# Reordering of the per-tile schedule on the tensor, vector and scalar engines, with split gram and product steps and an earlier wait on the ids load

A Trainium2 kernel in raw Bass, reviewed for correctness before it was run.

## The reference

~~~python
import numpy as np
import jax
import jax.numpy as jnp
def _softmax(x, axis=-1):
    return jax.nn.softmax(x, axis=axis)
def _gelu(x):
    return jax.nn.gelu(x, approximate=True)
def _silu(x):
    return jax.nn.silu(x)
def _sigmoid(x):
    return jax.nn.sigmoid(x)
def _layernorm(x, axis=-1, eps=1e-05):
    m = jnp.mean(x, axis=axis, keepdims=True)
    v = jnp.var(x, axis=axis, keepdims=True)
    return (x - m) / jnp.sqrt(v + eps)
def _scatter_add(tgt, idx, src, axis=0):
    return tgt.at[idx].add(src)
def _segment_sum(src, seg, n):
    return jax.ops.segment_sum(src, seg, n)
kernel_name = 'mk_dlrm_tower_d1_rec_r8_d074cc'
def setup_inputs(seed: int=0):
    np.random.seed(seed)
    _w = jnp.asarray
    def _rec_inputs():
        import jax
        import jax.numpy as jnp
        _tk = jax.random.key(seed)
        ids = jnp.stack([jax.random.randint(jax.random.fold_in(_tk, 200 + f), (512,), 0, v, jnp.int32) for f, v in enumerate([125000, 12500, 1250, 1000, 1000, 1000, 12500, 1000, 1000, 1250, 1000, 12500, 1250, 1250, 12500, 12500, 1250, 1250, 12500, 12500, 1000, 1250, 12500, 1250, 1000, 1000])], axis=1)
        tbl_0 = 0.05 * jax.random.normal(jax.random.fold_in(_tk, 500 + 0), (125000, 128), jnp.float32)
        tbl_1 = 0.05 * jax.random.normal(jax.random.fold_in(_tk, 500 + 1), (12500, 128), jnp.float32)
        tbl_2 = 0.05 * jax.random.normal(jax.random.fold_in(_tk, 500 + 2), (1250, 128), jnp.float32)
        tbl_3 = 0.05 * jax.random.normal(jax.random.fold_in(_tk, 500 + 3), (1000, 128), jnp.float32)
        tbl_4 = 0.05 * jax.random.normal(jax.random.fold_in(_tk, 500 + 4), (1000, 128), jnp.float32)
        tbl_5 = 0.05 * jax.random.normal(jax.random.fold_in(_tk, 500 + 5), (1000, 128), jnp.float32)
        tbl_6 = 0.05 * jax.random.normal(jax.random.fold_in(_tk, 500 + 6), (12500, 128), jnp.float32)
        tbl_7 = 0.05 * jax.random.normal(jax.random.fold_in(_tk, 500 + 7), (1000, 128), jnp.float32)
        tbl_8 = 0.05 * jax.random.normal(jax.random.fold_in(_tk, 500 + 8), (1000, 128), jnp.float32)
        tbl_9 = 0.05 * jax.random.normal(jax.random.fold_in(_tk, 500 + 9), (1250, 128), jnp.float32)
        tbl_10 = 0.05 * jax.random.normal(jax.random.fold_in(_tk, 500 + 10), (1000, 128), jnp.float32)
        tbl_11 = 0.05 * jax.random.normal(jax.random.fold_in(_tk, 500 + 11), (12500, 128), jnp.float32)
        tbl_12 = 0.05 * jax.random.normal(jax.random.fold_in(_tk, 500 + 12), (1250, 128), jnp.float32)
        tbl_13 = 0.05 * jax.random.normal(jax.random.fold_in(_tk, 500 + 13), (1250, 128), jnp.float32)
        tbl_14 = 0.05 * jax.random.normal(jax.random.fold_in(_tk, 500 + 14), (12500, 128), jnp.float32)
        tbl_15 = 0.05 * jax.random.normal(jax.random.fold_in(_tk, 500 + 15), (12500, 128), jnp.float32)
        tbl_16 = 0.05 * jax.random.normal(jax.random.fold_in(_tk, 500 + 16), (1250, 128), jnp.float32)
        tbl_17 = 0.05 * jax.random.normal(jax.random.fold_in(_tk, 500 + 17), (1250, 128), jnp.float32)
        tbl_18 = 0.05 * jax.random.normal(jax.random.fold_in(_tk, 500 + 18), (12500, 128), jnp.float32)
        tbl_19 = 0.05 * jax.random.normal(jax.random.fold_in(_tk, 500 + 19), (12500, 128), jnp.float32)
        tbl_20 = 0.05 * jax.random.normal(jax.random.fold_in(_tk, 500 + 20), (1000, 128), jnp.float32)
        tbl_21 = 0.05 * jax.random.normal(jax.random.fold_in(_tk, 500 + 21), (1250, 128), jnp.float32)
        tbl_22 = 0.05 * jax.random.normal(jax.random.fold_in(_tk, 500 + 22), (12500, 128), jnp.float32)
        tbl_23 = 0.05 * jax.random.normal(jax.random.fold_in(_tk, 500 + 23), (1250, 128), jnp.float32)
        tbl_24 = 0.05 * jax.random.normal(jax.random.fold_in(_tk, 500 + 24), (1000, 128), jnp.float32)
        tbl_25 = 0.05 * jax.random.normal(jax.random.fold_in(_tk, 500 + 25), (1000, 128), jnp.float32)
        _rk = jax.random.fold_in(_tk, 7)
        r_bottom_output = -0.000520686 + 1.00062 * jax.random.normal(jax.random.fold_in(_rk, 101), (512, 128), jnp.float32)
        W_top1 = 0.0456912 * jax.random.normal(jax.random.fold_in(_tk, 801), (479, 512), jnp.float32)
        W_top2 = 0.0441942 * jax.random.normal(jax.random.fold_in(_tk, 802), (512, 256), jnp.float32)
        W_top3 = 0.0625 * jax.random.normal(jax.random.fold_in(_tk, 803), (256, 1), jnp.float32)
        b_top1 = jnp.zeros((512,), jnp.float32)
        b_top2 = jnp.zeros((256,), jnp.float32)
        return (r_bottom_output, ids, tbl_0, tbl_1, tbl_2, tbl_3, tbl_4, tbl_5, tbl_6, tbl_7, tbl_8, tbl_9, tbl_10, tbl_11, tbl_12, tbl_13, tbl_14, tbl_15, tbl_16, tbl_17, tbl_18, tbl_19, tbl_20, tbl_21, tbl_22, tbl_23, tbl_24, tbl_25, W_top1, b_top1, W_top2, b_top2, W_top3)
    r_bottom_output, ids, tbl_0, tbl_1, tbl_2, tbl_3, tbl_4, tbl_5, tbl_6, tbl_7, tbl_8, tbl_9, tbl_10, tbl_11, tbl_12, tbl_13, tbl_14, tbl_15, tbl_16, tbl_17, tbl_18, tbl_19, tbl_20, tbl_21, tbl_22, tbl_23, tbl_24, tbl_25, W_top1, b_top1, W_top2, b_top2, W_top3 = _rec_inputs()
    def _L0_rec_setup():
        import jax, jax.numpy as jnp
        import numpy as np
        NUM_FEATURES = 27
        _TRIU_I, _TRIU_J = np.triu_indices(NUM_FEATURES, k=1)
        key = jax.random.key(seed)
        k1, k2 = jax.random.split(key)
        bottom_output = jax.random.normal(k1, (2048, 128), dtype=jnp.float32)
        embeddings = jax.random.normal(k2, (2048, 26, 128), dtype=jnp.float32)
        return {'bottom_output': bottom_output, 'embeddings': embeddings}
    _L0_rec_all = _L0_rec_setup()
    _L0_rec_in = {k: v for k, v in _L0_rec_all.items() if k in ()}
    del _L0_rec_all
    return {'r_bottom_output': r_bottom_output, 'ids': ids, 'tbl_0': tbl_0, 'tbl_1': tbl_1, 'tbl_2': tbl_2, 'tbl_3': tbl_3, 'tbl_4': tbl_4, 'tbl_5': tbl_5, 'tbl_6': tbl_6, 'tbl_7': tbl_7, 'tbl_8': tbl_8, 'tbl_9': tbl_9, 'tbl_10': tbl_10, 'tbl_11': tbl_11, 'tbl_12': tbl_12, 'tbl_13': tbl_13, 'tbl_14': tbl_14, 'tbl_15': tbl_15, 'tbl_16': tbl_16, 'tbl_17': tbl_17, 'tbl_18': tbl_18, 'tbl_19': tbl_19, 'tbl_20': tbl_20, 'tbl_21': tbl_21, 'tbl_22': tbl_22, 'tbl_23': tbl_23, 'tbl_24': tbl_24, 'tbl_25': tbl_25, 'W_top1': W_top1, 'b_top1': b_top1, 'W_top2': W_top2, 'b_top2': b_top2, 'W_top3': W_top3}
def reference(r_bottom_output, ids, tbl_0, tbl_1, tbl_2, tbl_3, tbl_4, tbl_5, tbl_6, tbl_7, tbl_8, tbl_9, tbl_10, tbl_11, tbl_12, tbl_13, tbl_14, tbl_15, tbl_16, tbl_17, tbl_18, tbl_19, tbl_20, tbl_21, tbl_22, tbl_23, tbl_24, tbl_25, W_top1, b_top1, W_top2, b_top2, W_top3):
    import jax
    import jax.numpy as jnp
    def _L0_rec_ref(bottom_output, embeddings):
        import jax, jax.numpy as jnp
        import numpy as np
        NUM_FEATURES = 27
        _TRIU_I, _TRIU_J = np.triu_indices(NUM_FEATURES, k=1)
        all_emb = jnp.concatenate([bottom_output[:, None, :], embeddings], axis=1)
        gram = jnp.einsum('bfd,bgd->bfg', all_emb, all_emb)
        return gram[:, _TRIU_I, _TRIU_J]
    e = jnp.stack([tbl_0[ids[:, 0]], tbl_1[ids[:, 1]], tbl_2[ids[:, 2]], tbl_3[ids[:, 3]], tbl_4[ids[:, 4]], tbl_5[ids[:, 5]], tbl_6[ids[:, 6]], tbl_7[ids[:, 7]], tbl_8[ids[:, 8]], tbl_9[ids[:, 9]], tbl_10[ids[:, 10]], tbl_11[ids[:, 11]], tbl_12[ids[:, 12]], tbl_13[ids[:, 13]], tbl_14[ids[:, 14]], tbl_15[ids[:, 15]], tbl_16[ids[:, 16]], tbl_17[ids[:, 17]], tbl_18[ids[:, 18]], tbl_19[ids[:, 19]], tbl_20[ids[:, 20]], tbl_21[ids[:, 21]], tbl_22[ids[:, 22]], tbl_23[ids[:, 23]], tbl_24[ids[:, 24]], tbl_25[ids[:, 25]]], axis=1)
    z = _L0_rec_ref(r_bottom_output, e)
    z = z.reshape(z.shape[0], -1)
    h = jnp.concatenate([z, r_bottom_output], axis=1)
    h = jnp.maximum(h @ W_top1 + b_top1, 0.0)
    h = jnp.maximum(h @ W_top2 + b_top2, 0.0)
    y = h @ W_top3
    return y
_drawn_inputs = setup_inputs
def setup_inputs(seed=0):
    import zlib
    import numpy as np
    out = dict(_drawn_inputs(seed))
    spreads = {'b_top1': (0.0, 0.1), 'b_top2': (0.0, 0.1)}
    factors = {}
    for name, (base, spread) in spreads.items():
        noise = np.random.default_rng([zlib.crc32(name.encode()), seed]).standard_normal(out[name].shape)
        drawn = base * np.exp(spread * noise) if base else spread * noise
        out[name] = jnp.asarray(drawn.astype(out[name].dtype))
    for name, factor in factors.items():
        out[name] = (out[name] * factor).astype(out[name].dtype)
    return out
~~~

## The kernel before

This version passed the check below.

~~~python
import concourse.bass as bass
from concourse import mybir
from contextlib import ExitStack
B = 512
D = 128
TABLES = 26
FEATURES = TABLES + 1
TILES = B // 128
LAST = TILES - 1
GROUPS = 32
BANK_GROUPS = GROUPS // 2
ROWS = COLS = FEATURES - 1
KTILES = 4
FIRST = FEATURES - 4 * KTILES
TURNS = [(range(FIRST + 4 * j, FIRST + 4 * j + 4), FIRST + 3 + 4 * j, j, 0) for j in range(4)] + [
    (range(7, 11), 10, 0, 14),
    (range(3, 7), 6, 1, 18),
    (range(1, 3), 2, 2, 22)]
SECOND_TURN = {j: n for n, (_, _, j, row) in enumerate(TURNS) if row}
BIAS_QUADRANT, BIAS_ROW = 3, 31
N1, N2 = 512, 256
K2 = N1 // 128
LOOKED_UP = [3, 4, 5, 7, 8, 10, 20, 24, 25]
LOOKED = len(LOOKED_UP)
VOCAB = 1000
VP = 125
VP_MAIN = VP // 16 * 16
VK = VOCAB // VP
FIRST_CHUNKS = 2
RING = 3
HOT_RING = 14
CHUNKS = KTILES + 1 + 2
CHUNK_RING = 2 * RING
SLOT_TABLE = [None] + LOOKED_UP + [f for f in range(TABLES) if f not in LOOKED_UP]
def dve_tiles(i):
    return VK - 1 - i % 2
def act_tiles_before(i):
    return i * VK - sum(dve_tiles(j) for j in range(i))
BANKS = [range(g, min(g + 4, FEATURES)) for g in range(LOOKED + 1, FEATURES, 4)]
def tower(nc, bottom, ids, hot_ids, tables, w1, w2, b2, w3, out):
    fp32, fp32r, i32 = mybir.dt.float32, mybir.dt.float32r, mybir.dt.int32
    ALU, ACT = mybir.AluOpType, mybir.ActivationFunctionType
    ctx = ExitStack()
    with ctx:
        def sb(name, shape, dt=fp32):
            return ctx.enter_context(nc.sbuf_tensor(name, shape, dt))
        def pb(name, shape):
            return ctx.enter_context(nc.psum_tensor(name, shape, fp32))
        def sem(name):
            return ctx.enter_context(nc.semaphore(name))
        idx = sb("idx", [128, TILES * TABLES], i32)
        hot = sb("hot", [128, RING, B], i32)
        row0 = sb("row0", [VP, 1], i32)
        row0f = sb("row0f", [VP, 1])
        minus_k = sb("minus_k", [VP, 2])
        tab = sb("tab", [128, RING, VK, D])
        tab_hi = sb("tab_hi", [VP, 2, VK, D], fp32r)
        tab_lo = sb("tab_lo", [VP, 2, VK, D], fp32r)
        square = sb("square", [VP, B])
        onehot = sb("onehot", [VP, HOT_RING, B], fp32r)
        bot = sb("bot", [128, TILES, D])
        emb = sb("emb", [128, 2, TABLES - LOOKED, D])
        embT_flat = sb("embT", [128, TILES * 128 * FEATURES + 8])
        embT = embT_flat[:, 0:TILES * 128 * FEATURES].rearrange("d (t p f) -> d t p f", p=128, f=FEATURES)
        bot_hi = sb("bot_hi", [128, TILES, 128], fp32r)
        bot_lo = sb("bot_lo", [128, TILES, 128], fp32r)
        sel = sb("sel", [128, len(TURNS), 4, 32])
        rows = sb("rows", [128, 2, COLS, GROUPS])
        prod_hi = sb("prod_hi", [128, KTILES, 128], fp32r)
        prod_lo = sb("prod_lo", [128, KTILES, 128], fp32r)
        w_hi = sb("w_hi", [128, CHUNKS, N1], fp32r)
        w_lo = sb("w_lo", [128, CHUNKS, N1], fp32r)
        b2s = sb("b2s", [1, N2])
        w3s = sb("w3s", [128, N2])
        b2_hi = sb("b2_hi", [1, N2], fp32r)
        b2_lo = sb("b2_lo", [1, N2], fp32r)
        ones = sb("ones", [128, 128])
        ones_r = sb("ones_r", [1, 128], fp32r)
        ident = sb("ident", [128, 128])
        h1 = sb("h1", [128, N1])
        h1T_hi = sb("h1T_hi", [128, K2, 128], fp32r)
        h1T_lo = sb("h1T_lo", [128, K2, 128], fp32r)
        h2w = sb("h2w", [128, N2])
        y = sb("y", [128, TILES])
        pT = [pb(f"pT{i}", [128, 512]) for i in range(2)]
        pG = [pb(f"pG{i}", [128, 2, 512]) for i in range(2)]
        pH1 = pb("pH1", [128, N1])
        pH2 = pb("pH2", [128, N2])
        s_ids = sem("s_ids")
        s_hotids = [sem(f"s_hotids{i}") for i in range(LOOKED)]
        s_tab = [sem(f"s_tab{i}") for i in range(LOOKED)]
        s_tab0_rest = sem("s_tab0_rest")
        s_bot = sem("s_bot")
        s_w = [sem(f"s_w{c}") for c in range(CHUNKS)]
        s_small = sem("s_small")
        s_b2 = sem("s_b2")
        s_ident0 = sem("s_ident0")
        s_ident = sem("s_ident")
        s_row0 = sem("s_row0")
        s_row0f = sem("s_row0f")
        s_rel = sem("s_rel")
        s_ones = sem("s_ones")
        s_pad = sem("s_pad")
        s_sel0 = sem("s_sel0")
        s_sel = sem("s_sel")
        s_prod1 = sem("s_prod1")
        s_row = [[sem(f"s_row{t}_{k}") for k in range(len(BANKS))] for t in range(TILES)]
        s_tabhi = sem("s_tabhi")
        s_tablo = sem("s_tablo")
        s_hotv = sem("s_hotv")
        s_sq = sem("s_sq")
        s_hota = sem("s_hota")
        s_look = sem("s_look")
        s_lookc = sem("s_lookc")
        s_bank = sem("s_bank")
        s_bankv = sem("s_bankv")
        s_banka = sem("s_banka")
        s_bothi = sem("s_bothi")
        s_botlo = sem("s_botlo")
        s_whi = sem("s_whi")
        s_wlo = sem("s_wlo")
        s_gram = sem("s_gram")
        s_rowsa = sem("s_rowsa")
        s_rowsv = sem("s_rowsv")
        s_turn = sem("s_turn")
        s_phi = sem("s_phi")
        s_plo = sem("s_plo")
        s_l1 = sem("s_l1")
        s_h1 = sem("s_h1")
        s_h1p = sem("s_h1p")
        s_h1hi = sem("s_h1hi")
        s_h1lo = sem("s_h1lo")
        s_l2 = sem("s_l2")
        s_y = sem("s_y")
        s_out = sem("s_out")
        block = ctx.enter_context(nc.Block())
        w1_hi, w1_lo = w_hi[:, 0:KTILES + 1, :], w_lo[:, 0:KTILES + 1, :]
        w2_hi, w2_lo = (w[:, KTILES + 1:, :].rearrange("p c (k n) -> p (c k) n", n=N2) for w in (w_hi, w_lo))
        def bank_slots(t, i):
            slots = BANKS[i]
            return embT[:, t, :, slots[0]:slots[-1] + 1].rearrange("d p f -> d f p")
        def bank(t, i):
            return pT[(t * len(BANKS) + i) % 2][:, 0:128 * len(BANKS[i])].rearrange(
                "d (f p) -> d f p", p=128)
        def hot_rows(i, k):
            return onehot[:, (i * VK + k) % HOT_RING, :]
        def wait_hot_free(engine, i, k):
            if i * VK + k >= HOT_RING:
                engine.wait_ge(s_look, i * VK + k - HOT_RING + 1)
        def chunk(c):
            table = (LOOKED + (c % CHUNK_RING) // 2) % RING
            return tab[:, table, VK // 2 * (c % 2):VK // 2 * (c % 2 + 1), :].rearrange("p k d -> p (k d)")
        def even(t, i):
            return (t * len(BANKS) + i) % 2 == 0
        def gram_blocks(t):
            return pG[t % 2][:, :, 0:BANK_GROUPS * COLS].rearrange("p b (i c) -> p b i c", c=COLS)
        def h1_turned(t, half):
            return pG[t % 2][:, half, 0:256].rearrange("p (k b) -> p k b", b=128)
        def products(t):
            return pG[t % 2][:, 0, :].rearrange("r (k p) -> r k p", p=128)
        def copy_rows(copy, t, half):
            return copy(rows[:, t % 2, :, BANK_GROUPS * half:BANK_GROUPS * (half + 1)],
                        gram_blocks(t)[:, half, :, :].rearrange("r i c -> r c i"))
        def h1_parts(t):
            if t < LAST:
                return [(pH1[:, :], slice(0, N1))]
            return [(pH1[:, 0:N1 // 2], slice(0, N1 // 2)), (pT[1][:, 0:N1 // 2], slice(N1 // 2, N1))]
        @block.sync
        def _(sp):
            def load_table(i, p0, p1, k0, k1, loaded):
                sp.dma_start(tab[p0:p1, i % RING, k0:k1, :], tables[LOOKED_UP[i]].rearrange(
                    "(p k) d -> p k d", k=VK)[p0:p1, k0:k1, :]).then_inc(loaded, 16)
            def load_lookup(i):
                if i >= RING:
                    sp.wait_ge(s_look, (i - RING + 1) * VK)
                sp.dma_start(hot[:, i % RING, :], hot_ids[i:i + 1, :].broadcast_to([128, B])).then_inc(s_hotids[i], 16)
                load_table(i, 0, VP_MAIN, 0, VK, s_tab[i])
                load_table(i, VP_MAIN, VP, 0, VK, s_tab[i])
            def load_weights(c):
                if c < CHUNK_RING:
                    sp.wait_ge(s_look, (LOOKED - RING + c // 2 + 1) * VK)
                else:
                    sp.wait_ge(s_wlo, c - CHUNK_RING + 1)
                if c <= KTILES:
                    dst, src = chunk(c), w1[:, c, :]
                else:
                    dst = chunk(c).rearrange("p (k n) -> p k n", n=N2)
                    src = w2.rearrange("(k p) n -> p k n", p=128)[:, 2 * (c - KTILES - 1):2 * (c - KTILES), :]
                sp.dma_start(dst, src).then_inc(s_w[c], 16)
            sp.dma_start(idx[:, :], ids.rearrange("(p t) f -> p (t f)", t=TILES)).then_inc(s_ids, 16)
            load_table(0, 0, VP_MAIN, 0, VK // 2, s_tab[0])
            load_table(0, VP_MAIN, VP, 0, VK, s_tab[0])
            load_table(0, 0, VP_MAIN, VK // 2, VK, s_tab0_rest)
            sp.dma_start(bot[:, :, :], bottom.rearrange("(p t) d -> p t d", t=TILES)).then_inc(s_bot, 16)
            load_lookup(1)
            load_lookup(2)
            sp.dma_start(b2s[:, :], b2.unsqueeze(0)).then_inc(s_small, 16)
            sp.dma_start(w3s[:, :], w3.rearrange("n o -> o n").broadcast_to([128, N2])).then_inc(s_small, 16)
            for i in range(RING, LOOKED):
                load_lookup(i)
            for c in range(CHUNKS):
                load_weights(c)
            sp.wait_ge(s_y, TILES)
            sp.dma_start(out.rearrange("(p t) o -> p (t o)", t=TILES), y[:, :]).then_inc(s_out, 16)
            sp.wait_ge(s_out, 16)
        @block.gpsimd
        def _(pool):
            nc.gpsimd.iota(row0[:, :], [[0, 1]], base=0, channel_multiplier=VK).then_inc(s_row0, 1)
            nc.gpsimd.memset(ident[:, :], 0.0).then_inc(s_ident0, 1)
            pool.wait_ge(s_ident0, 1)
            nc.gpsimd.affine_select(out=ident[:, :], in_=ident[:, :], compare_op=ALU.not_equal, fill=1.0,
                                    base=0, pattern=[[-1, 128]], channel_multiplier=1).then_inc(s_ident, 1)
            pool.wait_ge(s_ids, 16)
            for t in range(TILES):
                for i, slots in enumerate(BANKS):
                    if t >= 2:
                        pool.wait_ge(s_bank, 1 + (t - 2) * len(BANKS) + i + 1)
                    for g in slots:
                        f = SLOT_TABLE[g]
                        c = t * TABLES + f
                        nc.gpsimd.indirect_dma_start(
                            out=emb[:, t % 2, g - LOOKED - 1, :], out_offset=None, in_=tables[f],
                            in_offset=bass.IndirectOffsetOnAxis(ap=idx[:, c:c + 1], axis=0),
                        ).then_inc(s_row[t][i], 16)
        @block.vector
        def _(dve):
            def copy_bank(t, i):
                if even(t, i):
                    dve.wait_ge(s_bank, 1 + t * len(BANKS) + i + 1)
                    nc.vector.tensor_copy(bank_slots(t, i), bank(t, i)).then_inc(s_bankv, 1)
            def subtract(lo, whole, hi):
                return nc.vector.tensor_tensor(lo, whole, hi, ALU.subtract)
            def low_products(t):
                if t > 0:
                    dve.wait_ge(s_l1, t)
                else:
                    dve.wait_ge(s_prod1, 2)
                dve.wait_ge(s_phi, t + 1)
                subtract(prod_lo[0:127, :, :], products(t)[0:127, :, :], prod_hi[0:127, :, :]).then_inc(s_plo, 1)
            def second_rows(t):
                dve.wait_ge(s_gram, 2 * t + 2)
                if t >= 2:
                    dve.wait_ge(s_turn, t - 1)
                copy_rows(nc.vector.tensor_copy, t, 1).then_inc(s_rowsv, 1)
            def low_weights(c0, c1):
                for c in range(c0, c1):
                    dve.wait_ge(s_whi, c + 1)
                    subtract(w_lo[:, c, :], chunk(c), w_hi[:, c, :]).then_inc(s_wlo, 1)
            def low_h1(t):
                for half in range(2):
                    dve.wait_ge(s_h1hi, 2 * t + half + 1)
                    if t > 0:
                        dve.wait_ge(s_l2, t)
                    subtract(h1T_lo[:, 2 * half:2 * half + 2, :], h1_turned(t, half),
                             h1T_hi[:, 2 * half:2 * half + 2, :]).then_inc(s_h1lo, 1)
            def layer3(t):
                dve.wait_ge(s_l2, t + 1)
                if t > 0:
                    dve.wait_ge(s_y, t)
                nc.vector.scalar_tensor_tensor(out=h2w[:, :], in0=pH2[:, :], scalar=0.0, in1=w3s[:, :],
                                               op0=ALU.max, op1=ALU.mult, accum_out=y[:, t:t + 1]).then_inc(s_y, 1)
            for m in range(2):
                nc.vector.memset(minus_k[:, m:m + 1], -float(VK - 2 + m))
            nc.vector.memset(ones[:, :], 1.0).then_inc(s_ones, 1)
            nc.vector.memset(embT_flat[:, TILES * 128 * FEATURES:], 0.0).then_inc(s_pad, 1)
            nc.vector.memset(prod_lo[:, :, :].bitcast(fp32), 0.0).then_inc(s_prod1, 1)
            nc.vector.memset(sel[:, :, :, :], 0.0).then_inc(s_sel0, 1)
            dve.wait_ge(s_row0, 1)
            nc.vector.tensor_copy(row0f[:, :], row0[:, :]).then_inc(s_row0f, 1)
            dve.wait_ge(s_sel0, 1)
            dve.wait_ge(s_ident, 1)
            for n, (_, features, j, row) in enumerate(TURNS):
                nc.vector.tensor_copy(sel[:, n, :, row:row + features], ident[:, :].rearrange(
                    "r (s f) -> r s f", f=32)[:, :, 0:features]).then_inc(s_sel, 1)
            dve.wait_ge(s_row0f, 1)
            for i in range(LOOKED):
                dve.wait_ge(s_hotids[i], 16)
                nc.vector.tensor_scalar(hot[0:VP, i % RING, :], hot[0:VP, i % RING, :], row0f[:, :], None,
                                        ALU.subtract).then_inc(s_rel, 1)
                dve.wait_ge(s_rel, i + 1)
                for k in range(dve_tiles(i)):
                    wait_hot_free(dve, i, k)
                    nc.vector.tensor_scalar(hot_rows(i, k), hot[0:VP, i % RING, :], float(k), None,
                                            ALU.is_equal).then_inc(s_hotv, 1)
                dve.wait_ge(s_tabhi, i + 2)
                if i >= 2:
                    dve.wait_ge(s_look, (i - 1) * VK)
                subtract(tab_lo[:, i % 2, :, :], tab[0:VP, i % RING, :, :], tab_hi[:, i % 2, :, :]).then_inc(s_tablo, 1)
                if 2 <= i < 2 + len(BANKS):
                    copy_bank(0, i - 2)
            low_weights(0, FIRST_CHUNKS)
            for i in range(LOOKED - 2, len(BANKS)):
                copy_bank(0, i)
            dve.wait_ge(s_bothi, 1)
            subtract(bot_lo[:, :, :], embT[:, :, :, 0], bot_hi[:, :, :]).then_inc(s_botlo, 1)
            dve.wait_ge(s_small, 32)
            nc.vector.tensor_copy(ones_r[:, :], ones[0:1, :]).then_inc(s_b2, 1)
            nc.vector.tensor_copy(b2_hi[:, :], b2s[:, :]).then_inc(s_b2, 1)
            dve.wait_ge(s_b2, 2)
            subtract(b2_lo[:, :], b2s[:, :], b2_hi[:, :]).then_inc(s_b2, 1)
            copy_bank(1, 0)
            copy_bank(1, 1)
            low_weights(2, 3)
            copy_bank(1, 2)
            copy_bank(1, 3)
            low_weights(3, 4)
            copy_bank(1, 4)
            low_weights(4, KTILES + 1)
            second_rows(0)
            low_products(0)
            second_rows(1)
            low_weights(KTILES + 1, CHUNKS)
            low_products(1)
            copy_bank(2, 0)
            low_h1(0)
            layer3(0)
            low_h1(1)
            copy_bank(2, 2)
            layer3(1)
            copy_bank(2, 4)
            second_rows(2)
            low_products(2)
            low_h1(2)
            layer3(2)
            copy_bank(3, 1)
            copy_bank(3, 3)
            second_rows(3)
            low_products(3)
            low_h1(3)
            layer3(3)
        @block.scalar
        def _(act):
            def copy_bank(t, i):
                if not even(t, i):
                    act.wait_ge(s_bank, 1 + t * len(BANKS) + i + 1)
                    nc.scalar.copy(bank_slots(t, i), bank(t, i)).then_inc(s_banka, 1)
            def start_lookup(i):
                if i >= 2:
                    act.wait_ge(s_look, (i - 1) * VK)
                step = VK // 2 if i == 0 else VK
                for k in range(0, VK, step):
                    if k == 0:
                        act.wait_ge(s_tab[i], 32)
                    else:
                        act.wait_ge(s_tab0_rest, 16)
                    nc.scalar.copy(tab_hi[:, i % 2, k:k + step, :], tab[0:VP, i % RING, k:k + step, :]).then_inc(s_tabhi, 1)
                act.wait_ge(s_rel, i + 1)
                for k in range(dve_tiles(i), VK):
                    n = act_tiles_before(i) + k - dve_tiles(i)
                    if n > 0:
                        act.wait_ge(s_hota, n)
                    nc.scalar.activation(square[:, :], hot[0:VP, i % RING, :], ACT.Square,
                                         bias=minus_k[:, k - VK + 2:k - VK + 3]).then_inc(s_sq, 1)
                    act.wait_ge(s_sq, n + 1)
                    wait_hot_free(act, i, k)
                    nc.scalar.activation(hot_rows(i, k), square[:, :], ACT.Relu,
                                         bias=ones[0:VP, 0:1], scale=-1.0).then_inc(s_hota, 1)
            def high_weights(c0, c1):
                for c in range(c0, c1):
                    act.wait_ge(s_w[c], 16)
                    nc.scalar.copy(w_hi[:, c, :], chunk(c)).then_inc(s_whi, 1)
            def high_products(t):
                if t > 0:
                    act.wait_ge(s_l1, t)
                act.wait_ge(s_turn, t + 1)
                nc.scalar.copy(prod_hi[0:127, :, :], products(t)[0:127, :, :]).then_inc(s_phi, 1)
            def first_rows(t):
                act.wait_ge(s_gram, 2 * t + 1)
                if t >= 2:
                    act.wait_ge(s_turn, t - 1)
                copy_rows(nc.scalar.copy, t, 0).then_inc(s_rowsa, 1)
            def relu(t, halves=(0, 1)):
                for half in halves:
                    act.wait_ge(s_l1, t + 1 if t < LAST else t + 1 + half)
                    if t > 0:
                        act.wait_ge(s_h1p, 2 * (t - 1) + half + 1)
                    cols = slice(N1 // 2 * half, N1 // 2 * (half + 1))
                    psum = pH1[:, cols] if t < LAST else h1_parts(t)[half][0]
                    nc.scalar.activation(h1[:, cols], psum, ACT.Relu).then_inc(s_h1, 1)
            def high_h1(t, halves=(0, 1)):
                for half in halves:
                    act.wait_ge(s_h1p, 2 * t + half + 1)
                    if t > 0:
                        act.wait_ge(s_l2, t)
                    nc.scalar.copy(h1T_hi[:, 2 * half:2 * half + 2, :], h1_turned(t, half)).then_inc(s_h1hi, 1)
            act.dma_start(hot[:, 0, :], hot_ids[0:1, :].broadcast_to([128, B])).then_inc(s_hotids[0], 16)
            act.wait_ge(s_ones, 1)
            nc.scalar.copy(prod_hi[:, :, :], ones[:, :].unsqueeze(1).broadcast_to([128, KTILES, 128])).then_inc(s_prod1, 1)
            start_lookup(0)
            for i in range(LOOKED):
                if i + 1 < LOOKED:
                    start_lookup(i + 1)
                else:
                    high_weights(0, FIRST_CHUNKS)
                if i == 0:
                    act.wait_ge(s_bank, 1)
                    nc.scalar.copy(embT[:, :, :, 0], pT[1][:, :].rearrange("d (t p) -> d t p", p=128)).then_inc(s_banka, 1)
                act.wait_ge(s_look, (i + 1) * VK)
                nc.scalar.copy(embT[:, :, :, 1 + i], pG[i % 2][:, 0, :].rearrange(
                    "d (t p) -> d t p", p=128)).then_inc(s_lookc, 1)
                if 0 < i <= len(BANKS):
                    copy_bank(0, i - 1)
            act.wait_ge(s_banka, 1)
            nc.scalar.copy(bot_hi[:, :, :], embT[:, :, :, 0]).then_inc(s_bothi, 1)
            copy_bank(1, 0)
            copy_bank(1, 1)
            high_weights(2, 3)
            copy_bank(1, 2)
            copy_bank(1, 3)
            high_weights(3, 4)
            copy_bank(1, 4)
            high_weights(4, KTILES + 1)
            act.wait_ge(s_prod1, 2)
            first_rows(0)
            first_rows(1)
            high_products(0)
            high_weights(KTILES + 1, CHUNKS)
            relu(0)
            high_products(1)
            high_h1(0)
            relu(1)
            copy_bank(2, 1)
            high_h1(1)
            copy_bank(2, 3)
            first_rows(2)
            high_products(2)
            copy_bank(3, 0)
            relu(2)
            high_h1(2)
            copy_bank(3, 2)
            copy_bank(3, 4)
            first_rows(3)
            high_products(3)
            for half in range(2):
                relu(3, [half])
                high_h1(3, [half])
        @block.tensor
        def _(pe):
            def transpose_bank(t, i):
                slots = BANKS[i]
                pe.wait_ge(s_row[t][i], 16 * len(slots))
                n = (t * len(BANKS) + i) // 2
                if not even(t, i):
                    pe.wait_ge(s_banka, 1 + n)
                elif n > 0:
                    pe.wait_ge(s_bankv, n)
                for m, g in enumerate(slots):
                    last = nc.tensor.transpose(bank(t, i)[:, m, :], emb[:, t % 2, g - LOOKED - 1, :], ident[:, :])
                last.then_inc(s_bank, 1)
            def gram(t, half):
                if half == 0:
                    copied = (t + 1) * len(BANKS)
                    pe.wait_ge(s_bankv, (copied + 1) // 2)
                    pe.wait_ge(s_banka, 1 + copied // 2)
                for i in range(BANK_GROUPS):
                    for s in range(4):
                        p = GROUPS * s + half * BANK_GROUPS + i
                        first = (t * 128 + p) * FEATURES
                        last = nc.tensor.matmul(gram_blocks(t)[32 * s:32 * s + 32, half, i, :],
                                                embT_flat[:, first:first + 32], embT[:, t, p, 1:FEATURES],
                                                start=True, stop=True)
                last.then_inc(s_gram, 1)
            def turn(t):
                if t == 0:
                    pe.wait_ge(s_sel, len(TURNS))
                pe.wait_ge(s_rowsa, t + 1)
                pe.wait_ge(s_rowsv, t + 1)
                for s in range(4):
                    for n, (columns, _, j, row) in enumerate(TURNS):
                        c = columns[0] - 1
                        last = nc.tensor.matmul(products(t)[32 * j:32 * j + 32, 0:len(columns), 32 * s:32 * s + 32],
                                                sel[:, n, s, :], rows[:, t % 2, c:c + len(columns), :],
                                                start=row == 0, stop=SECOND_TURN.get(j, n) == n)
                last.then_inc(s_turn, 1)
            def high_terms(psum, a_hi, b_hi, b_lo, start, ready):
                for k in range(b_hi.shape[1]):
                    ready(k)
                    nc.tensor.matmul(psum, a_hi[:, k, :], b_hi[:, k, :], start=start and k == 0, stop=False)
                    nc.tensor.matmul(psum, a_hi[:, k, :], b_lo[:, k, :], start=False, stop=False)
            def low_terms(psum, a_lo, b_hi, stop, ready):
                K = b_hi.shape[1]
                for k in range(K):
                    ready(k)
                    last = nc.tensor.matmul(psum, a_lo[:, k, :], b_hi[:, k, :], start=False, stop=stop and k == K - 1)
                return last
            def layer1_bottom(t):
                if t == 0:
                    pe.wait_ge(s_wlo, KTILES + 1)
                    pe.wait_ge(s_bothi, 1)
                    pe.wait_ge(s_botlo, 1)
                else:
                    pe.wait_ge(s_h1, 2 * t)
                for psum, cols in h1_parts(t):
                    high_terms(psum, bot_hi[:, t:t + 1, :], w1_hi[:, KTILES:, cols], w1_lo[:, KTILES:, cols], True,
                               lambda k: None)
                    low_terms(psum, bot_lo[:, t:t + 1, :], w1_hi[:, KTILES:, cols], False, lambda k: None)
            def layer1_high(t, part):
                psum, cols = part
                high_terms(psum, prod_hi, w1_hi[:, 0:KTILES, cols], w1_lo[:, 0:KTILES, cols], False,
                           lambda k: pe.wait_ge(s_phi, t + 1))
            def layer1_low(t, part):
                psum, cols = part
                low_terms(psum, prod_lo, w1_hi[:, 0:KTILES, cols], True,
                          lambda k: pe.wait_ge(s_plo, t + 1)).then_inc(s_l1, 1)
            def layer1_products(t):
                for part in h1_parts(t):
                    layer1_high(t, part)
                    layer1_low(t, part)
            def transpose_h1(t, halves=(0, 1)):
                for half in halves:
                    pe.wait_ge(s_h1, 2 * t + half + 1)
                    for n in range(2):
                        col = 128 * (2 * half + n)
                        last = nc.tensor.transpose(h1_turned(t, half)[:, n, :], h1[:, col:col + 128], ident[:, :])
                    last.then_inc(s_h1p, 1)
            def layer2_high(t, half):
                if half == 0:
                    if t == 0:
                        pe.wait_ge(s_wlo, CHUNKS)
                        pe.wait_ge(s_b2, 3)
                    else:
                        pe.wait_ge(s_y, t)
                    nc.tensor.matmul(pH2[:, :], ones_r[:, :], b2_hi[:, :], start=True, stop=False)
                    nc.tensor.matmul(pH2[:, :], ones_r[:, :], b2_lo[:, :], start=False, stop=False)
                tiles = slice(2 * half, 2 * half + 2)
                high_terms(pH2[:, :], h1T_hi[:, tiles, :], w2_hi[:, tiles, :], w2_lo[:, tiles, :], False,
                           lambda k: pe.wait_ge(s_h1hi, 2 * t + half + 1))
            def layer2_low(t, half):
                tiles = slice(2 * half, 2 * half + 2)
                last = low_terms(pH2[:, :], h1T_lo[:, tiles, :], w2_hi[:, tiles, :], half == 1,
                                 lambda k: pe.wait_ge(s_h1lo, 2 * t + half + 1))
                if half == 1:
                    last.then_inc(s_l2, 1)
            def layer2(t):
                for half in range(2):
                    layer2_high(t, half)
                for half in range(2):
                    layer2_low(t, half)
            for i in range(LOOKED):
                if i >= 2:
                    pe.wait_ge(s_lookc, i - 1)
                for k in range(VK):
                    pe.wait_ge(s_tabhi, i + 1 if i == 0 and k < VK // 2 else i + 2)
                    if k < dve_tiles(i):
                        pe.wait_ge(s_hotv, i * VK - act_tiles_before(i) + k + 1)
                    else:
                        pe.wait_ge(s_hota, act_tiles_before(i) + k - dve_tiles(i) + 1)
                    nc.tensor.matmul(pG[i % 2][:, 0, :], tab_hi[:, i % 2, k, :], hot_rows(i, k),
                                     start=(k == 0), stop=False)
                pe.wait_ge(s_tablo, i + 1)
                for k in range(VK):
                    nc.tensor.matmul(pG[i % 2][:, 0, :], tab_lo[:, i % 2, k, :], hot_rows(i, k),
                                     start=False, stop=(k == VK - 1)).then_inc(s_look, 1)
                if i == 0:
                    pe.wait_ge(s_ident, 1)
                    pe.wait_ge(s_bot, 16)
                    for t in range(TILES):
                        last = nc.tensor.transpose(pT[1][:, 128 * t:128 * (t + 1)], bot[:, t, :], ident[:, :])
                    last.then_inc(s_bank, 1)
                elif i <= len(BANKS):
                    transpose_bank(0, i - 1)
            transpose_bank(1, 0)
            transpose_bank(1, 1)
            pe.wait_ge(s_lookc, LOOKED)
            pe.wait_ge(s_pad, 1)
            gram(0, 0)
            transpose_bank(1, 2)
            transpose_bank(1, 3)
            transpose_bank(1, 4)
            gram(0, 1)
            gram(1, 0)
            turn(0)
            gram(1, 1)
            layer1_bottom(0)
            layer1_products(0)
            turn(1)
            transpose_bank(2, 0)
            transpose_h1(0)
            layer1_bottom(1)
            layer1_products(1)
            transpose_bank(2, 1)
            layer2(0)
            transpose_h1(1)
            transpose_bank(2, 2)
            layer2(1)
            transpose_bank(2, 3)
            transpose_bank(2, 4)
            gram(2, 0)
            gram(2, 1)
            turn(2)
            transpose_bank(3, 0)
            layer1_bottom(2)
            layer1_products(2)
            transpose_h1(2)
            layer2(2)
            transpose_bank(3, 1)
            transpose_bank(3, 2)
            transpose_bank(3, 3)
            transpose_bank(3, 4)
            gram(3, 0)
            gram(3, 1)
            layer1_bottom(3)
            turn(3)
            first, second = h1_parts(3)
            layer1_high(3, first)
            layer1_low(3, first)
            layer1_high(3, second)
            transpose_h1(3, [0])
            layer1_low(3, second)
            layer2_high(3, 0)
            transpose_h1(3, [1])
            layer2_low(3, 0)
            layer2_high(3, 1)
            layer2_low(3, 1)
def weight_rows():
    import numpy as np
    zero = FEATURES * (FEATURES - 1) // 2 + D + 1
    feature = [0] + [f + 1 for f in SLOT_TABLE[1:]]
    rows = np.full((4, 32, KTILES + 1), zero)
    place = {(f, g): (j, row + f, k) for columns, features, j, row in TURNS
             for k, g in enumerate(columns) for f in range(min(features, g))}
    for (f, g), at in place.items():
        a, b = sorted((feature[f], feature[g]))
        rows[at] = a * (2 * FEATURES - a - 1) // 2 + b - a - 1
    rows[BIAS_QUADRANT, BIAS_ROW, 0] = zero - 1
    rows = rows.reshape(128, KTILES + 1)
    rows[:, KTILES] = zero - 1 - D + np.arange(D)
    return rows
def kernel(**inputs):
    import numpy as np
    import concourse.bacc as bacc
    from concourse import mybir
    from concourse.bass_utils import run_bass_kernel_spmd as run
    nc = bacc.Bacc("TRN2", target_bir_lowering=False, num_devices=1)
    w1 = np.asarray(inputs["W_top1"])
    b1 = np.asarray(inputs["b_top1"])
    ids = np.asarray(inputs["ids"])
    arrays = {"bottom": inputs["r_bottom_output"], "ids": ids}
    arrays["hot_ids"] = ids.reshape(128, TILES, TABLES).transpose(2, 1, 0)[LOOKED_UP].reshape(LOOKED, B)
    arrays.update({f"tbl_{f}": inputs[f"tbl_{f}"] for f in range(TABLES)})
    arrays["w1"] = np.concatenate([w1, b1[None], np.zeros_like(b1[None])])[weight_rows()]
    arrays.update({"w2": inputs["W_top2"], "b2": inputs["b_top2"], "w3": inputs["W_top3"]})
    arrays = {name: np.ascontiguousarray(a) for name, a in arrays.items()}
    aps = {name: nc.dram_tensor(name, a.shape, mybir.dt.from_np(a.dtype), kind="ExternalInput").ap()
           for name, a in arrays.items()}
    out = nc.dram_tensor("out", (B, 1), mybir.dt.float32, kind="ExternalOutput").ap()
    tower(nc, aps["bottom"], aps["ids"], aps["hot_ids"], [aps[f"tbl_{f}"] for f in range(TABLES)],
          aps["w1"], aps["w2"], aps["b2"], aps["w3"], out)
    r = run(nc, [arrays], core_ids=[0])
    return r.results[0]["out"]
~~~

## The change

The change shortens the critical path after the table lookups. Tile 0's gram, row copies and turn are pulled ahead of the remaining tile 1 transposes, and tile 1's gram is cut into quarters that fill the gaps between tile 0's layer 1 matmuls. For the last tile the high and low product splits are done in two parts, so that layer 1 can start on the first two K tiles early. The index load is given the DMA queues to itself before the table and hot-id loads start, so that the row gathers begin sooner.

~~~diff
--- before.py
+++ after.py
@@ -187,8 +187,9 @@
                     dst = chunk(c).rearrange("p (k n) -> p k n", n=N2)
                     src = w2.rearrange("(k p) n -> p k n", p=128)[:, 2 * (c - KTILES - 1):2 * (c - KTILES), :]
                 sp.dma_start(dst, src).then_inc(s_w[c], 16)
             sp.dma_start(idx[:, :], ids.rearrange("(p t) f -> p (t f)", t=TILES)).then_inc(s_ids, 16)
+            sp.wait_ge(s_ids, 16)
             load_table(0, 0, VP_MAIN, 0, VK // 2, s_tab[0])
             load_table(0, VP_MAIN, VP, 0, VK, s_tab[0])
             load_table(0, 0, VP_MAIN, VK // 2, VK, s_tab0_rest)
             sp.dma_start(bot[:, :, :], bottom.rearrange("(p t) d -> p t d", t=TILES)).then_inc(s_bot, 16)
@@ -229,15 +230,16 @@
                     dve.wait_ge(s_bank, 1 + t * len(BANKS) + i + 1)
                     nc.vector.tensor_copy(bank_slots(t, i), bank(t, i)).then_inc(s_bankv, 1)
             def subtract(lo, whole, hi):
                 return nc.vector.tensor_tensor(lo, whole, hi, ALU.subtract)
-            def low_products(t):
+            def low_products(t, part=None):
+                ks = slice(0, KTILES) if part is None else slice(2 * part, 2 * part + 2)
                 if t > 0:
                     dve.wait_ge(s_l1, t)
                 else:
                     dve.wait_ge(s_prod1, 2)
-                dve.wait_ge(s_phi, t + 1)
-                subtract(prod_lo[0:127, :, :], products(t)[0:127, :, :], prod_hi[0:127, :, :]).then_inc(s_plo, 1)
+                dve.wait_ge(s_phi, t + 1 if part is None else t + 2)
+                subtract(prod_lo[0:127, ks, :], products(t)[0:127, ks, :], prod_hi[0:127, ks, :]).then_inc(s_plo, 1)
             def second_rows(t):
                 dve.wait_ge(s_gram, 2 * t + 2)
                 if t >= 2:
                     dve.wait_ge(s_turn, t - 1)
@@ -300,33 +302,31 @@
             subtract(b2_lo[:, :], b2s[:, :], b2_hi[:, :]).then_inc(s_b2, 1)
             copy_bank(1, 0)
             copy_bank(1, 1)
             low_weights(2, 3)
-            copy_bank(1, 2)
+            second_rows(0)
             copy_bank(1, 3)
-            low_weights(3, 4)
-            copy_bank(1, 4)
-            low_weights(4, KTILES + 1)
-            second_rows(0)
+            low_weights(3, KTILES + 1)
             low_products(0)
+            low_weights(KTILES + 1, CHUNKS)
             second_rows(1)
-            low_weights(KTILES + 1, CHUNKS)
+            low_h1(0)
+            layer3(0)
             low_products(1)
             copy_bank(2, 0)
-            low_h1(0)
-            layer3(0)
+            copy_bank(2, 2)
             low_h1(1)
-            copy_bank(2, 2)
             layer3(1)
             copy_bank(2, 4)
             second_rows(2)
             low_products(2)
+            copy_bank(3, 1)
             low_h1(2)
             layer3(2)
-            copy_bank(3, 1)
             copy_bank(3, 3)
             second_rows(3)
-            low_products(3)
+            for part in range(2):
+                low_products(3, part)
             low_h1(3)
             layer3(3)
         @block.scalar
         def _(act):
@@ -358,13 +358,14 @@
             def high_weights(c0, c1):
                 for c in range(c0, c1):
                     act.wait_ge(s_w[c], 16)
                     nc.scalar.copy(w_hi[:, c, :], chunk(c)).then_inc(s_whi, 1)
-            def high_products(t):
+            def high_products(t, part=None):
+                ks = slice(0, KTILES) if part is None else slice(2 * part, 2 * part + 2)
                 if t > 0:
                     act.wait_ge(s_l1, t)
                 act.wait_ge(s_turn, t + 1)
-                nc.scalar.copy(prod_hi[0:127, :, :], products(t)[0:127, :, :]).then_inc(s_phi, 1)
+                nc.scalar.copy(prod_hi[0:127, ks, :], products(t)[0:127, ks, :]).then_inc(s_phi, 1)
             def first_rows(t):
                 act.wait_ge(s_gram, 2 * t + 1)
                 if t >= 2:
                     act.wait_ge(s_turn, t - 1)
@@ -382,8 +383,9 @@
                     act.wait_ge(s_h1p, 2 * t + half + 1)
                     if t > 0:
                         act.wait_ge(s_l2, t)
                     nc.scalar.copy(h1T_hi[:, 2 * half:2 * half + 2, :], h1_turned(t, half)).then_inc(s_h1hi, 1)
+            act.wait_ge(s_ids, 16)
             act.dma_start(hot[:, 0, :], hot_ids[0:1, :].broadcast_to([128, B])).then_inc(s_hotids[0], 16)
             act.wait_ge(s_ones, 1)
             nc.scalar.copy(prod_hi[:, :, :], ones[:, :].unsqueeze(1).broadcast_to([128, KTILES, 128])).then_inc(s_prod1, 1)
             start_lookup(0)
@@ -404,34 +406,33 @@
             nc.scalar.copy(bot_hi[:, :, :], embT[:, :, :, 0]).then_inc(s_bothi, 1)
             copy_bank(1, 0)
             copy_bank(1, 1)
             high_weights(2, 3)
+            first_rows(0)
             copy_bank(1, 2)
-            copy_bank(1, 3)
-            high_weights(3, 4)
+            high_weights(3, KTILES + 1)
+            act.wait_ge(s_prod1, 2)
+            high_products(0)
             copy_bank(1, 4)
-            high_weights(4, KTILES + 1)
-            act.wait_ge(s_prod1, 2)
-            first_rows(0)
+            high_weights(KTILES + 1, CHUNKS)
             first_rows(1)
-            high_products(0)
-            high_weights(KTILES + 1, CHUNKS)
             relu(0)
+            high_h1(0)
             high_products(1)
-            high_h1(0)
+            copy_bank(2, 1)
             relu(1)
-            copy_bank(2, 1)
+            copy_bank(2, 3)
             high_h1(1)
-            copy_bank(2, 3)
             first_rows(2)
+            copy_bank(3, 0)
             high_products(2)
-            copy_bank(3, 0)
             relu(2)
             high_h1(2)
             copy_bank(3, 2)
             copy_bank(3, 4)
             first_rows(3)
-            high_products(3)
+            for part in range(2):
+                high_products(3, part)
             for half in range(2):
                 relu(3, [half])
                 high_h1(3, [half])
         @block.tensor
@@ -446,21 +447,22 @@
                     pe.wait_ge(s_bankv, n)
                 for m, g in enumerate(slots):
                     last = nc.tensor.transpose(bank(t, i)[:, m, :], emb[:, t % 2, g - LOOKED - 1, :], ident[:, :])
                 last.then_inc(s_bank, 1)
-            def gram(t, half):
-                if half == 0:
+            def gram(t, half, quarters=(0, 1)):
+                if half == 0 and quarters[0] == 0:
                     copied = (t + 1) * len(BANKS)
                     pe.wait_ge(s_bankv, (copied + 1) // 2)
                     pe.wait_ge(s_banka, 1 + copied // 2)
-                for i in range(BANK_GROUPS):
+                for i in range(BANK_GROUPS // 2 * quarters[0], BANK_GROUPS // 2 * (quarters[-1] + 1)):
                     for s in range(4):
                         p = GROUPS * s + half * BANK_GROUPS + i
                         first = (t * 128 + p) * FEATURES
                         last = nc.tensor.matmul(gram_blocks(t)[32 * s:32 * s + 32, half, i, :],
                                                 embT_flat[:, first:first + 32], embT[:, t, p, 1:FEATURES],
                                                 start=True, stop=True)
-                last.then_inc(s_gram, 1)
+                if quarters[-1] == 1:
+                    last.then_inc(s_gram, 1)
             def turn(t):
                 if t == 0:
                     pe.wait_ge(s_sel, len(TURNS))
                 pe.wait_ge(s_rowsa, t + 1)
@@ -493,16 +495,18 @@
                 for psum, cols in h1_parts(t):
                     high_terms(psum, bot_hi[:, t:t + 1, :], w1_hi[:, KTILES:, cols], w1_lo[:, KTILES:, cols], True,
                                lambda k: None)
                     low_terms(psum, bot_lo[:, t:t + 1, :], w1_hi[:, KTILES:, cols], False, lambda k: None)
-            def layer1_high(t, part):
+            def parts_to(t, k):
+                return t + 1 if t < LAST else t + 1 + k // 2
+            def layer1_high(t, part, k0=0, k1=KTILES):
                 psum, cols = part
-                high_terms(psum, prod_hi, w1_hi[:, 0:KTILES, cols], w1_lo[:, 0:KTILES, cols], False,
-                           lambda k: pe.wait_ge(s_phi, t + 1))
+                high_terms(psum, prod_hi[:, k0:k1, :], w1_hi[:, k0:k1, cols], w1_lo[:, k0:k1, cols], False,
+                           lambda k: pe.wait_ge(s_phi, parts_to(t, k0 + k)))
             def layer1_low(t, part):
                 psum, cols = part
                 low_terms(psum, prod_lo, w1_hi[:, 0:KTILES, cols], True,
-                          lambda k: pe.wait_ge(s_plo, t + 1)).then_inc(s_l1, 1)
+                          lambda k: pe.wait_ge(s_plo, parts_to(t, k))).then_inc(s_l1, 1)
             def layer1_products(t):
                 for part in h1_parts(t):
                     layer1_high(t, part)
                     layer1_low(t, part)
@@ -563,38 +567,43 @@
             transpose_bank(1, 1)
             pe.wait_ge(s_lookc, LOOKED)
             pe.wait_ge(s_pad, 1)
             gram(0, 0)
+            gram(0, 1)
             transpose_bank(1, 2)
+            turn(0)
             transpose_bank(1, 3)
             transpose_bank(1, 4)
-            gram(0, 1)
-            gram(1, 0)
-            turn(0)
-            gram(1, 1)
             layer1_bottom(0)
-            layer1_products(0)
+            whole, = h1_parts(0)
+            gram(1, 0, [0])
+            layer1_high(0, whole, 0, 2)
+            gram(1, 0, [1])
+            layer1_high(0, whole, 2, 4)
+            gram(1, 1, [0])
+            layer1_low(0, whole)
+            gram(1, 1, [1])
+            transpose_h1(0)
             turn(1)
+            layer2(0)
             transpose_bank(2, 0)
-            transpose_h1(0)
             layer1_bottom(1)
             layer1_products(1)
             transpose_bank(2, 1)
-            layer2(0)
+            transpose_bank(2, 2)
             transpose_h1(1)
-            transpose_bank(2, 2)
+            transpose_bank(2, 3)
             layer2(1)
-            transpose_bank(2, 3)
             transpose_bank(2, 4)
             gram(2, 0)
             gram(2, 1)
+            transpose_bank(3, 0)
             turn(2)
-            transpose_bank(3, 0)
             layer1_bottom(2)
             layer1_products(2)
+            transpose_bank(3, 1)
             transpose_h1(2)
             layer2(2)
-            transpose_bank(3, 1)
             transpose_bank(3, 2)
             transpose_bank(3, 3)
             transpose_bank(3, 4)
             gram(3, 0)
~~~

## The check

The check is the build for the chip, then a run in the instruction-level simulator with its race detector on. The run must end, and the outputs must be finite and agree with the reference within bounds. The ways it can end:

A. it passes
B. a data race: two accesses to the same memory (SBUF, PSUM or DRAM) that nothing orders, a PSUM bank conflict among them
C. a semaphore race: a wait that different increments can meet, or an increment or clear that is not ordered with a wait and can change what the wait sees
D. deadlock or hang: instructions wait on each other for ever, whether the build finds the cycle, the simulator stops, or the run times out
E. NaN or inf turns up in an output or on the way
F. wrong values: finite, but they differ from the reference by more than the check allows
G. a read of memory that was never written or still holds another tile's data, or an access out of bounds
H. the build refuses the kernel: no space, an operand or instruction that the hardware rules do not allow, or a check of the builder such as low-precision accumulation
I. the chip stops the program with an error

## The review, before the run

**Split product counts (least trusted).** `s_phi` is 1, 2, 3 after tiles 0 to 2, then 4 and 5 for the two parts of tile 3; `s_plo` runs the same way. `parts_to(3, k)` gives 4 for k=0,1 and 5 for k=2,3, which matches. `low_products(3, part)` waits `s_phi` ≥ `t + 2` = 5 for both parts. DVE therefore never reads the product bank while ACT is still reading its second part there; PSUM is guarded by bank, not by address. PE may read `prod_hi[:, 0:2]` while ACT writes `[:, 2:4]`, which is disjoint. `transpose_h1(3, [0])` overwrites `products(3)`, but `layer1_low(3, first)` has already waited `s_plo` ≥ 5.

**Quartered gram.** The ranges are 0–8 and 8–16. The wait is in quarter 0 of half 0, and `s_gram` moves only after quarter 1, so it still counts two per tile. `first_rows(1)` waits 3 and `second_rows(1)` waits 4. The quarters write `pG[1]`, while the open layer 1 group is in `pH1`. `start=True` clears written-bits only in its own bank, so layer 1's partial sums survive. `pG[1]` bank 0 is free because PE waited `s_lookc` ≥ 9.

**pT ring.** Transposes are still issued in (t, i) order, so `s_bank` thresholds keep their meaning.
- DVE copies (1,1), (1,3), (2,0), (2,2), (2,4), (3,1), (3,3) in order.
- ACT copies (1,0), (1,2), (1,4), (2,1), (2,3), (3,0), (3,2), (3,4) in order.
- `gram(1,0,[0])` needs `s_bankv` ≥ 5, met by (1,3), and `s_banka` ≥ 6, met by (1,4).
- `gram(2,0)` needs 8 and 8; `gram(3,0)` needs 10 and 11. All are reached.

**Deadlock, tile 0 to 1.**
- `turn(0)` needs both row copies, which need only `gram(0, *)`.
- ACT then runs (1,2), weights 3–4, `high_products(0)` and (1,4). The last needs `s_bank` 11, and PE's transpose (1,4) needs only `s_banka` 5 from copy (1,2).
- `layer1_bottom(0)` needs `s_wlo` 5. DVE gets there after copy (1,3), which needs `s_bank` 10, already issued by PE.
- `gram(1,1,[1])` follows `layer1_low(0)`, which needs `low_products(0)`. That precedes `second_rows(1)` on DVE, so there is no cycle.
- `transpose_h1(0)` needs `relu(0)`, placed after `first_rows(1)`, whose gram half has been issued.
- `turn(1)` comes before `layer2(0)`, so `high_products(1)` can run. `low_products(1)` follows `layer3(0)`, which needs `layer2(0)`, issued before `layer1_products(1)`.

**Deadlock, tiles 1 to 3.** ACT's copy (2,3) now precedes `high_h1(1)`. PE issues transpose (2,3) after `transpose_h1(1)` and before `layer2(1)`, and needs only copy (2,1) for it. DVE's copy (2,2) before `low_h1(1)` needs transpose (2,2), issued earlier. Copy (3,0) before `high_products(2)` matches transpose (3,0) before `turn(2)`. Copy (3,1) before `low_h1(2)` matches transpose (3,1) before `transpose_h1(2)`.

**Reuse of pG, rows and h1.**
- `transpose_h1(0)` overwrites `products(0)` after PE waited `s_plo` ≥ 1. Bank 1 was released by `s_rowsv`.
- `gram(2, *)` overwrites `h1_turned(0)` after `layer2(0)` waited `s_h1lo` ≥ 2.
- `gram(3, *)` is covered by `layer2(1)` in the same way.
- `rows` is guarded by `s_turn` ≥ t-1, `h1` by `s_h1p`, `h1T_*` by `s_l2`, `pH1` by `s_h1` ≥ 2t and `pH2` by `s_y`.
- `first_rows(0)` now precedes the `s_prod1` wait, but it writes only `rows` and reads only `pG[0]`. `high_products(0)` still follows the wait.

**embT overrun.** The 32-column stationary for p=127 reads slots 0–4 of the next tile. The lookups and the bottom copy wrote those; bank copies touch only slots 10–26.

**Weights.** Chunk 6 reuses chunk 0's space after `s_wlo` ≥ 1, as before. Low splits still run in order.

**Head of the kernel.** The new `s_ids` waits on SP and ACT depend only on a DMA that SP issues first.

**Shapes and numerics.** `whole, = h1_parts(0)` unpacks one pair. The K slices cover 0–2 and 2–4, with the terms in the same order as before.

Chances: A 93, B 2.5, C 0.5, D 2, E 0.3, F 0.8, G 0.4, H 0.4, I 0.1.

Forecast: A

## The result

The version passed the check. It also gave the right result on a Trainium2 chip.

## An earlier try

An earlier version of this change failed with a data race:

~~~text
PsumBankConflict: PSUM bank conflict (core 0): DVE READ(pG1) and the earlier Activation READ(pG1) both use PSUM bank 4, partitions 0-31, and nothing orders them: the earlier instruction is Activation instruction #87 and engine DVE is only synchronized with Activation instructions through #86. Two engines may not access one 2048-byte PSUM bank within the same 32-partition quadrant at the same time, reads included and whether or not their bytes overlap (here partitions 0-126 on Activation and 0-126 on DVE): the bank is one single-ported RAM per partition and the hardware does not arbitrate. On trn2 the NEFF runs to completion and NRT reports TRAINIUM_NC_ERROR_TYPE_PSUM_COLLISION (NRT_EXEC_COMPLETED_WITH_ERR, code 1004), a colliding read can return corrupted data and a colliding Activation or DVE write is mostly dropped; measured for every pairing of a PE write, an Activation read or write and a DVE read or write in one block, clean across quadrants and across banks. Order the two with a semaphore wait, or put them on different banks. (neuron-cc's scheduler fences such pairs, in a pass concourse does not run; Tile serializes the accesses to each PSUM bank.)
[cut]
~~~

From that version to this one:

~~~diff
--- before.py
+++ after.py
@@ -237,7 +237,7 @@
                     dve.wait_ge(s_l1, t)
                 else:
                     dve.wait_ge(s_prod1, 2)
-                dve.wait_ge(s_phi, t + 1 + (part or 0))
+                dve.wait_ge(s_phi, t + 1 if part is None else t + 2)
                 subtract(prod_lo[0:127, ks, :], products(t)[0:127, ks, :], prod_hi[0:127, ks, :]).then_inc(s_plo, 1)
             def second_rows(t):
                 dve.wait_ge(s_gram, 2 * t + 2)
~~~

## Which parts matter

Each of these was run through the same check:

- the change without its part at lines 366 to 427 (from `nc.scalar.copy(prod_hi[0:127, :, :], products(t)[0:127, :, :]).then_in`) of the kernel before: deadlocked ("DeadlockException: Deadlock detected! / simulate(): machine quiescent with 10 timeline(s) still parked — deadlock: /   core 0 I-105: parked on SemWait { wait: SyncWait { sync_type: semaphore, id: 186, ant_name: Some("s_y"), wait_mode: sem_ge_imm, wait_value: Some(4), wait_reg: None }, receive_overhead_ns: 0 }")

## Why

**Product bank of the last tile.** `products(3)` is `pG[1][:, 0, :]`. ACT reads it in two copies into `prod_hi`, and DVE reads it in two subtracts. What orders them is `dve.wait_ge(s_phi, t + 1 if part is None else t + 2)`. `s_phi` is 3 after tiles 0 to 2, then 4 and 5 after the two ACT copies. Both DVE parts wait for 5, so ACT has left the bank before DVE enters it.

The earlier try decides this place. Its wait was `t + 1 + (part or 0)`, so part 0 asked only for 4. DVE could then read K tiles 0 and 1 while ACT read K tiles 2 and 3. The columns are disjoint, but the simulator reported `DVE READ(pG1) and the earlier Activation READ(pG1) both use PSUM bank 4`. That wait is the only difference between the two versions. The Trainium skill's PSUM page gives the rule: two engines collide on a bank and 32-partition quadrant, reads against reads included.

The split still lets the PE start before ACT's second copy is done, because `parts_to` lets `layer1_high` use `prod_hi` K tiles 0 and 1 at `s_phi` 4. ACT then writes other columns of an SBUF buffer, where the bank rule does not apply.

**Turn of tile 0.** On PE, `turn(0)` now stands before `transpose_bank(1, 3)` and `transpose_bank(1, 4)`. It waits for `s_rowsa` ≥ 1, raised by `first_rows(0)`, and `s_rowsv` ≥ 1, raised by `second_rows(0)`. On ACT, `first_rows(0)` now stands before `copy_bank(1, 4)`. On DVE, `second_rows(0)` stands before `copy_bank(1, 3)`. Both row copies need only `s_gram` 1 and 2, which `gram(0, 0)` and `gram(0, 1)` have already raised.

The run without lines 366 to 427 restores the old ACT order there. By line number it also drops ACT's `s_ids` wait and the `ks` slice in the copy of `high_products`; taking those out adds no wait. In that order `copy_bank(1, 4)` comes before `first_rows(0)`, while on PE `turn(0)` comes before `transpose_bank(1, 4)`. PE waits in `turn(0)` for `first_rows(0)`. ACT waits in `copy_bank(1, 4)` for `s_bank` ≥ 11, which `transpose_bank(1, 4)` would raise. Neither can move, and the run deadlocked. The printed text names only the wait on `s_y` ≥ 4, which is SP's wait before the output store. The cycle itself comes from reading the code.

By line number, the final loop over `high_products(3, part)` lies outside that range. So the deadlock is not explained by a missing fifth increment of `s_phi`. Leaving that loop out alone would stop `s_phi` at 4 and leave DVE waiting for 5; not run.

**Quartered gram of tile 1.** The quarters write `pG[1]` while layer 1 accumulates in `pH1`, so their `start=True` clears no layer 1 bits. `if quarters[-1] == 1:` keeps `s_gram` at two increments per tile. An increment per quarter would release `first_rows(1)` before `gram(1, 0, [1])` and let ACT read a bank PE still writes; not run.

**Copy counts.** Transposes keep their (t, i) order. `gram(1, 0, [0])` needs `s_bankv` 5 and `s_banka` 6, reached by copies (1, 3) and (1, 4). The last gram needs 10 and 11, which are the totals.

The evidence does not settle whether the other reorderings, the quarters or the `s_ids` waits are each needed, nor whether the kernel became faster. No run isolates them and no timing is printed.

## On a chip

This version also gave the right result on a Trainium2 chip, so the values of that run are settled. The Trainium skill's PSUM page says colliding reads near the edge of the overlap can be wrong without an error being raised, so the ordering rests on the waits in the code and the race detector rather than on one good chip run. Nothing shown gives chip timing.

## The review in hindsight

The forecast was right, and the step that decided it was the first one: "`low_products(3, part)` waits `s_phi` ≥ `t + 2` = 5 for both parts." With the remark that PSUM is "guarded by bank, not by address", it closes exactly the place where the earlier try raced. The review also gave that place the least trust.

The deadlock check of tile 0 was right as well. It notes that "`turn(0)` needs both row copies, which need only `gram(0, *)`" and then places copy (1, 4) later on ACT. What it leaves unsaid is that `first_rows(0)` standing before `copy_bank(1, 4)` is what prevents the cycle through `s_bank` ≥ 11; the deadlock of the run without the ACT reordering agrees with that. The order it lists contains that fact, so this is a matter of stress and not an error.

The counts it gives for `s_bankv`, `s_banka` and `s_gram` agree with the code.

## What to carry to other kernels

When a PSUM read is split into parts shared by two engines, check the semaphore value each part waits for against every access the other engine still makes to that bank. Disjoint columns and two reads are no excuse. When work is moved earlier on one engine, write down the order on each engine it waits for, and check that no producer stands behind a wait that the moved step itself delays. Reordering one engine's list without its partners' lists can deadlock, as the run without the ACT part did.
